# A change to a kernel

A Trainium2 kernel in raw Bass. Each change is traced through the code before it is run; then its result is given, and at the end why.

## The inputs

From the reference program:

~~~python
kernel_name = 'mk_flamingo_gated_d1_seqx_r4_a6e964'
~~~

The reference program's inputs, by name, type and shape:

~~~text
x: float32 [4, 512, 512]
ctx_1024: float32 [4, 512, 256]
g_xattn: float32 [1]
g_ffn: float32 [1]
L0_xattn_Wq: float32 [128, 256]
L0_xattn_bq: float32 [128]
L0_xattn_Wk: float32 [128, 256]
L0_xattn_bk: float32 [128]
L0_ffn_wg_router: float32 [32, 512]
L0_ffn_w_gate: float32 [32, 512, 352]
L0_ffn_w_up: float32 [32, 512, 352]
L0_ffn_w_down: float32 [32, 352, 512]
L0_ffn_ws_gate: float32 [512, 704]
L0_ffn_ws_up: float32 [512, 704]
L0_ffn_ws_down: float32 [704, 512]
~~~

## The kernel

This version passes the check below. Parts that the changes do not touch are left out, as marked.

~~~python
from contextlib import ExitStack
import concourse.bass as bass
from concourse import mybir
F32 = mybir.dt.float32
F32R = mybir.dt.float32r
BF16 = mybir.dt.bfloat16
I32 = mybir.dt.int32
ALU = mybir.AluOpType
ACT = mybir.ActivationFunctionType
AX = mybir.AxisListType.X
P = 128
EPS = 1e-5
TOPK = 6
GATE, UP, DOWN = range(3)
def gated_attention_moe(nc, x, ctx_in, g_xattn, g_ffn, Wq, bq, Wk, bk, wg_router, w_gate, w_up, w_down,
                        ws_gate, ws_up, ws_down, out):
    B, L, D = x.shape
    CX = ctx_in.shape[2]
    E, _, F = w_gate.shape
    T = B * L
    NT = T // P
    LT = L // P
    KD = D // P
# ... lines 24 to 40 left out
    RING = 3 * LT
    KS, FS = -(-HALVES * F // P), HALVES * F
    TILES = KS * B
    assert HALVES == 2 and LT == 4 and KD == 4 and D == 512 and L == 512 and NBLK == 6 and E % 2 == 0
    assert KS == 6 and FS - (KS - 1) * P == HALF and B == 4
    xn_dram = nc.dram_tensor("xn_rows", (T + P, D), F32, kind="Internal").ap()
    x_rows = x.rearrange("b l d -> (b l) d")
    ctx_rows = ctx_in.rearrange("b l d -> (b l) d")
    out_rows = out.rearrange("b l d -> (b l) d")
    with ExitStack() as stack:
        def sb(name, shape, dt=F32):
            return stack.enter_context(nc.sbuf_tensor(name, shape, dt))
        def sem(name):
            return stack.enter_context(nc.semaphore(name))
        bank = [stack.enter_context(nc.psum_tensor(f"bank{i}", [P, 512], F32)) for i in range(8)]
        x_home = ExitStack()
        x_sb = x_home.enter_context(nc.sbuf_tensor("x_sb", [P, RING, D], F32))
        x_home.close()
        ys = [sb(f"ys{j}", [P, D]) for j in range(BLK)]
        eT1 = [sb(f"eT1_{s}", [P, KD, MAIN], F32R) for s in range(2)]
        half_sum = sb("half_sum", [P, D])
        w_home = ExitStack()
        gu_hi = w_home.enter_context(nc.sbuf_tensor("gu_hi", [P, KD, 2 * FS], F32R))
        dn_hi = w_home.enter_context(nc.sbuf_tensor("dn_hi", [P, KS, D], F32R))
        low_home = ExitStack()
        gu_raw = low_home.enter_context(nc.sbuf_tensor("gu_raw", [P, KD, 2 * FS], F32))
        dn_raw = low_home.enter_context(nc.sbuf_tensor("dn_raw", [P, KS, D], F32))
        low_home.close()
        gu_lo = w_home.enter_context(nc.sbuf_tensor("gu_lo", [P, KD, 2 * FS], F32R))
        dn_lo = w_home.enter_context(nc.sbuf_tensor("dn_lo", [P, KS, D], F32R))
        w_home.close()
        e_full, e_pair, e_rest = [], [], []
        for s in range(2):
            e_full.append([sb(f"e_full{s}_{i}", [P, KD, 4 * P], F32R) for i in range(2)])
            e_pair.append([sb(f"e_pair{s}_{i}", [P, KD, P], F32R) for i in range(2)])
            e_rest.append(sb(f"e_rest{s}", [P, KD, P], F32R))
        e_down_w = [[sb(f"e_down{s}_{i}", [P, KF, D], F32R) for i in range(2)] for s in range(2)]
        h_home = ExitStack()
# ... lines 79 to 84 stand in the diff
        half_lo = sb("half_lo", [P, D])
        sb("rest_of_h", [P, (2 * KS - 1) * L - KF * 2 * MAIN - (KF + 2) * MAIN - D])
        n_home = ExitStack()
        xnT = [n_home.enter_context(nc.sbuf_tensor(f"xnT{s}", [P, KD, L], F32R)) for s in range(2)]
        n_home.close()
        eT0 = [sb(f"eT0_{s}", [P, KD, MAIN], F32R) for s in range(2)]
        sb("rest_of_xnT", [P, 2 * KD * (L - MAIN)])
        ident = sb("ident", [P, P])
        ones_bf = sb("ones_bf", [P, P], BF16)
        before = sb("before", [P, P], BF16)
# ... lines 95 to 105 left out
        def attention_memory():
            inner = ExitStack()
            def sa(name, shape, dt=F32):
                return inner.enter_context(nc.sbuf_tensor(name, shape, dt))
# ... lines 110 to 113 left out
            xl_home = ExitStack()
            A["ctxT"] = [xl_home.enter_context(nc.sbuf_tensor(f"ctxT{i}", [P, KC, L], F32R)) for i in range(2)]
            xl_home.close()
            A["xl"] = sa("xl", [P, LT, D])
            qk_home = ExitStack()
            A["qkT"] = [qk_home.enter_context(nc.sbuf_tensor(f"qkT{i}", [P, 2, L], F32R)) for i in range(2)]
            qk_home.close()
            A.update(
                attT=[sa(f"attT{i}", [P, KD, L], F32R) for i in range(2)],
                xlT=[sa(f"xlT{i}", [P, LT, KD, P], F32R) for i in range(2)],
                prob=[sa(f"prob{i}", [P, L]) for i in range(LT)],
                silu=[sa(f"silu{i}", [P, L]) for i in range(3)],
                xn=[sa(f"xn{i}", [P, D]) for i in range(2)],
# ... lines 127 to 133 left out
                neg_max=sa("neg_max", [P, LT]), psum_row=sa("psum_row", [P, LT]), r_row=sa("r_row", [P, LT]),
# ... lines 135 to 139 left out
        def expert_memory():
            inner = ExitStack()
            def sa(name, shape, dt=F32):
                return inner.enter_context(nc.sbuf_tensor(name, shape, dt))
            return inner, dict(
                raw=[sa(f"raw{p}", [P, KD if p < DOWN else KF, F if p < DOWN else D]) for p in range(3)],
                eg=[sa(f"eg{j}", [P, D]) for j in range(BLK)],
# ... lines 147 to 162 left out
        inner_a, A = attention_memory()
        inner_a.close()
        A["wqk"] = A["prob"][0][:].rearrange("p (a c) -> p a c", a=2)
# ... lines 166 to 171 stand in the diff
        eT = [eT0, eT1]
# ... lines 173 to 183 stand in the diff
        tp_hi = sem("tp_hi")
        tp_lo = sem("tp_lo")
# ... lines 186 to 188 left out
        stat_link = sem("stat_link")
        stats_done = sem("stats_done")
# ... lines 191 to 201 stand in the diff
        xn_stored = [sem(f"xn_stored{i}") for i in range(2)]
        logit_psum = sem("logit_psum")
# ... lines 204 to 268 left out
        CTX, XN = ["ctx0", "ctx1"], ["xn0", "xn1", "xn2", "xn3"]
        TURNS = [(LATER if f else FIRST) + (CTX if f < B - 1 else []) + XN for f in range(B)]
        UNITS = 4 + sum(len(names) for names in TURNS)
        def unit(f, name):
            if name[:3] == "ctx" and f == 0:
                u = int(name[3:])
            else:
                r = f - 1 if name[:3] == "ctx" else f + 1 if name == "lg" else f
                u = 4 + sum(len(names) for names in TURNS[:r]) + TURNS[r].index(name)
            return u, u % 2
# ... lines 279 to 282 left out
        wide_logits, logits_sb = bank[6], A["silu"][2]
# ... lines 284 to 298 left out
        def pass_event(eng, event, before, n=1):
# ... lines 300 to 319 left out
        block = stack.enter_context(nc.Block())
        @block.sync
        def _(sp):
            def load_ctx(b):
                sp.dma_start(A["ctx_sb"][:], ctx_rows[b * L:(b + 1) * L, :].rearrange("(t p) c -> p t c", p=P)
                             ).then_inc(ctx_loaded, 16)
            def load_x(b):
                r = b * LT % RING
                sp.dma_start(x_sb[:, r:r + LT, :],
                             x_rows[b * L:(b + 1) * L, :].rearrange("(t p) d -> p t d", p=P)).then_inc(x_in[b], 16)
            def load_shared():
                tall = lambda v: v.rearrange("(c p) f -> p c f", p=P)
                whole = (KS - 1) * P
                sp.dma_start(gu_raw[:, :, 0:FS], tall(ws_gate)).then_inc(s_raw_in[GATE], 16)
                sp.dma_start(gu_raw[:, :, KS * P:2 * FS], tall(ws_up[:, 0:whole])).then_inc(s_raw_in[UP], 16)
                sp.dma_start(gu_raw[:, :, FS:KS * P], tall(ws_up[:, whole:FS])).then_inc(s_raw_in[UP], 16)
                sp.dma_start(dn_raw[:, 0:KS - 1, :], tall(ws_down[0:whole, :])).then_inc(s_raw_in[DOWN], 16)
                sp.dma_start(dn_raw[0:HALF, KS - 1, :], ws_down[whole:FS, :]).then_inc(s_raw_in[DOWN], 16)
            def load_raw(e, p):
                src = expert_piece(e, p)
                if not (isinstance(e, int) and e == 0):
                    sp.wait_ge(w_ready, 3 * e - 2 + p)
                if p < DOWN:
                    sp.dma_start(raw[p][:], src.rearrange("(c p) f -> p c f", p=P)).then_inc(raw_in[p], 16)
                else:
                    sp.dma_start(raw[p][:, 0:KF - 1, :],
                                 src[0:(KF - 1) * P, :].rearrange("(c p) d -> p c d", p=P)).then_inc(raw_in[p], 16)
# ... lines 347 to 353 stand in the diff
                sp.wait_ge(shared_added, t + 1)
                sp.dma_start(out_rows[t * P:(t + 1) * P, :], x_tile(t)).then_inc(shared_stored, 16)
            load_ctx(0)
            sp.dma_start(A["wqk"][:, 0, :], Wq).then_inc(wqk_loaded, 16)
            sp.dma_start(A["wqk"][:, 1, :], Wk).then_inc(wqk_loaded, 16)
            sp.dma_start(A["rout"], wg_router).then_inc(wqk_loaded, 16)
            sp.dma_start(A["b_qk"][:, 0:1], bq.rearrange("(d a) -> d a", a=1)).then_inc(small_loaded, 16)
# ... lines 361 to 368 stand in the diff
                sp.dma_start(xn_dram[T + q * P // 2:T + (q + 1) * P // 2, :], A["xn"][q][0:P // 2, :]
# ... lines 370 to 377 stand in the diff
                if r + 2 < B:
                    sp.wait_ge(tp_psum, unit(r + 1, "ctx1")[0] + 1)
                    load_ctx(r + 2)
# ... lines 381 to 385 left out
                if r == 1:
                    sp.wait_ge(shared_stored, 16 * LT)
                    load_x(3)
            sp.wait_ge(attend_done, NT)
# ... lines 390 to 397 left out
            with sp.Fori(2, E) as e:
                for p in range(3):
                    load_raw(e, p)
            with sp.If(most_rows(sp) > MAIN):
                main_added(sp)
                def load_whole(e):
                    for p in range(2):
                        sp.dma_start(raw[p][:], expert_piece(e, p).rearrange("(c p) f -> p c f", p=P)
                                     ).then_inc(o_w_in, 16)
                    src = expert_piece(e, DOWN)
                    sp.dma_start(raw[DOWN][:, 0:KF - 1, :],
                                 src[0:(KF - 1) * P, :].rearrange("(c p) d -> p c d", p=P)).then_inc(o_w_in, 16)
                    sp.dma_start(raw[DOWN][0:FR, KF - 1, :], src[(KF - 1) * P:F, :]).then_inc(o_w_in, 16)
                load_whole(0)
                with sp.Fori(1, E) as e:
                    sp.wait_ge(o_down, REST * e)
                    load_whole(e)
                sp.wait_ge(o_added, 16 * REST * E)
# ... lines 416 to 421 stand in the diff
            pool.memset(ones_bf[:], 1.0).then_inc(consts_done, 1)
            pool.memset(A["minus_half"][:], -0.5).then_inc(consts_done, 1)
# ... lines 424 to 448 left out
            def inv_std(k, lo, n):
                pool.wait_ge(stats_done, k + 1)
                pool.nop(nofuse=True)
                pool.tensor_scalar(A["ve"][:, lo:lo + n], A["mv"][:, lo:lo + n, 1], EPS, None, ALU.add
                                   ).then_inc(rstd_link, 1)
                pool.tensor_scalar(A["neg_mean"][:, lo:lo + n], A["mv"][:, lo:lo + n, 0], -1.0, None, ALU.mult
# ... lines 455 to 459 left out
                pool.tensor_tensor(A["shift"][:, lo:lo + n], A["neg_mean"][:, lo:lo + n], A["rstd"][:, lo:lo + n],
                                   ALU.mult).then_inc(rstd_done, 1)
# ... lines 462 to 471 left out
            def gather(e, q, j):
                pool.nop(nofuse=True)
                pool.indirect_dma_start(out=S["eg"][j][:], out_offset=None, in_=xn_dram,
                                        in_offset=bass.IndirectOffsetOnAxis(ap=idx_of(q, j), axis=0)
                                        ).then_inc(eg_in[j], 16)
            def scatter(e, q, j):
# ... lines 478 to 480 left out
                pool.indirect_dma_start(out=out_rows, in_=ys[j][0:rows, :], in_offset=None,
                                        out_offset=bass.IndirectOffsetOnAxis(ap=add_of(q, j)[0:rows, :], axis=0),
                                        compute_op=ALU.add).then_inc(added[j], 16)
# ... lines 484 to 489 left out
            def pass_transfer(event):
                pool.nop(nofuse=True)
                pool.dma_start(S["unused"][0:1, 0:1], xn_dram[T:T + 1, 0:1]).then_inc(event, 16)
# ... lines 493 to 513 left out
            for q in range(2):
                pool.wait_ge(xn_stored[q], 16 * (1 + NT // 2))
# ... lines 516 to 527 left out
            with pool.If(most_rows(pool) > MAIN):
                main_added(pool)
                with pool.Fori(0, E) as e:
                    for j in range(REST):
# ... lines 532 to 537 left out
                        pool.indirect_dma_start(out=o_x[:], out_offset=None, in_=xn_dram,
# ... lines 539 to 542 left out
                        pool.indirect_dma_start(out=out_rows, in_=o_y[:], in_offset=None,
                                                out_offset=bass.IndirectOffsetOnAxis(ap=add_of(0, 0), axis=0),
                                                compute_op=ALU.add).then_inc(o_added, 16)
# ... lines 546 to 551 stand in the diff
                act.activation(dst, src if shape is None else shape(src), ACT.Copy).then_inc(tp_hi, 1)
            chunks = lambda v: v.rearrange("p (c t) -> p c t", t=P)
            def gate_up_hi(t):
# ... lines 555 to 560 left out
            def down_hi(k):
                if k == 0:
                    act.wait_ge(s_raw_in[DOWN], 32)
                if k < KS - 1:
                    ins = act.activation(dn_hi[:, k, :], dn_raw[:, k, :], ACT.Copy)
                else:
                    act.activation(dn_hi[0:HALF, k, :], dn_raw[0:HALF, k, :], ACT.Copy)
                    ins = act.activation(dn_hi[HALF:P, k, :], dn_raw[0:HALF, k, :], ACT.Copy)
                ins.then_inc(sw_hi_done, 1)
# ... lines 570 to 580 left out
            def ctx_hi(f, c):
                u, par = unit(f, f"ctx{c}")
                round_unit(u, par, A["ctxT"][0][:, c, :])
            def x_hi(f, lt):
                u, par = unit(f, f"x{lt}")
                round_unit(u, par, A["xlT"][0][:, lt, :, :], shape=chunks)
            def att_hi(f, mt):
                u, par = unit(f, f"att{mt}")
                round_unit(u, par, A["attT"][0][:, :, mt * P:(mt + 1) * P], shape=chunks)
            def xn_hi(f, lt):
                u, par = unit(f, f"xn{lt}")
                if lt == 0 and f:
                    act.wait_ge(gu_done, KS * f)
                round_unit(u, par, xnT[0][:, :, lt * P:(lt + 1) * P], shape=chunks)
            def qk_hi_part(f, j):
                act.wait_ge(qk_psum, 2 * f + j + 1)
                act.activation(A["qkT"][0][:, j, :], bank[2 + j][:], ACT.Identity, bias=A["b_qk"][:, j:j + 1]
                               ).then_inc(qk_hi, 1)
            def norm_x(f, lt):
                act.wait_ge(rstd_done, (1 + LT) * f + 1)
                act.activation(A["xl"][:, lt, :], x_tile(f * LT + lt), ACT.Identity, bias=A["shift"][:, lt:lt + 1],
                               scale=A["rstd"][:, lt:lt + 1]).then_inc(xl_done, 1)
            def soft(f, mt):
                act.wait_ge(max_done, f * LT + mt + 1)
                act.activation(A["prob"][mt][:], energy_bank(f, mt)[:], ACT.Exp,
                               bias=A["neg_max"][:, mt:mt + 1], accum_out=A["psum_row"][:, mt:mt + 1]
                               ).then_inc(exp_done, 1)
            def norm_prob(f, mt):
                act.wait_ge(recip_done, f * LT + mt + 1)
                act.activation(A["prob"][mt][:], A["prob"][mt][:], ACT.Copy,
# ... lines 611 to 618 stand in the diff
                act.wait_ge(wide_psum, s + 1)
                if s:
                    act.wait_ge(h_lo_done, KS * s)
                act.activation(logits_sb[:], wide_logits[:], ACT.Copy).then_inc(wide_copied, 1)
            def logits_hi(s):
                u, par = unit(s, "lg")
                act.wait_ge(tp_psum, u + 1)
# ... lines 626 to 632 left out
            def shared_silu(s, i):
# ... lines 634 to 638 left out
                if i < KS - 1:
                    act.activation(A["silu"][i % 3][:], low[:], ACT.Silu).then_inc(silu_done, 1)
                else:
                    act.activation(A["silu"][i % 3][HALF:P, :], low[0:HALF, :], ACT.Silu).then_inc(silu_done, 1)
            def shared_h_hi(s, i):
# ... lines 644 to 649 stand in the diff
            ctx_hi(0, 1)
            round_unit(2, 0, A["wqkT"][0][:].rearrange("p a c d -> p (a c) d"), shape=chunks)
            round_unit(3, 1, A["routT"][:, 0:KD, 0, :], KD * E, lambda v: v.rearrange("p (c e) -> p c e", e=E))
            act.wait_ge(small_loaded, 16 * 4)
# ... lines 654 to 671 stand in the diff
                if r:
                    copy_wide(r - 1)
                    norm_prob(r, 0)
                    norm_prob(r, 1)
                    x_hi(r, 0)
                    x_hi(r, 1)
                    soft(r, 2)
                    logits_hi(r - 1)
                    soft(r, 3)
                    shared_silu(r - 1, 0)
                    norm_x(r, 2)
                    norm_x(r, 3)
                    shared_h_hi(r - 1, 0)
                    norm_prob(r, 2)
                    norm_prob(r, 3)
# ... lines 687 to 691 left out
                    x_hi(r, 2)
                    x_hi(r, 3)
# ... lines 694 to 703 left out
                norm_x2(r, 0)
                if r == 0:
                    down_hi(0)
                    down_hi(1)
                norm_x2(r, 1)
# ... lines 709 to 714 stand in the diff
                xn_hi(r, 0)
                norm_x2(r, 2)
                if r + 1 < B:
                    qk_hi_part(r + 1, 0)
                    qk_hi_part(r + 1, 1)
                xn_hi(r, 1)
                norm_x2(r, 3)
                xn_hi(r, 2)
                if r + 1 < B:
                    norm_x(r + 1, 0)
                    norm_x(r + 1, 1)
# ... lines 726 to 734 stand in the diff
                    route_exp(r, 1)
                    route_exp(r, 2)
# ... lines 737 to 768 left out
            def act_expert(e, q, left, i):
                def silu(t, n):
# ... lines 771 to 799 left out
                def body(n, blocks):
                    silu(0, n)
# ... lines 802 to 827 left out
            with act.If(most_rows(act) > MAIN):
                main_added(act)
                with act.Fori(0, E) as e:
                    for j in range(REST):
# ... lines 832 to 835 left out
                        act.activation(S["silu"][:], bank[1][:, 0:F], ACT.Silu).then_inc(o_silu, 1)
# ... lines 837 to 850 left out
        def _(dve):
# ... lines 852 to 862 left out
            def gate_up_lo(t):
                dve.wait_ge(sw_hi_done, t + 1)
                for cols in (gate_cols(t), up_cols(t)) if t < KS - 1 else (mixed_cols,):
                    ins = dve.tensor_tensor(gu_lo[:, :, cols], gu_raw[:, :, cols], gu_hi[:, :, cols], ALU.subtract)
                ins.then_inc(sw_ready, 1)
# ... lines 868 to 892 left out
            def ctx_lo(f, c):
                u, par = unit(f, f"ctx{c}")
                rest_unit(u, par, A["ctxT"][0][:, c, :], A["ctxT"][1][:, c, :])
            def x_lo(f, lt):
                u, par = unit(f, f"x{lt}")
                rest_unit(u, par, A["xlT"][0][:, lt, :, :], A["xlT"][1][:, lt, :, :], shape=chunks)
            def att_lo(f, mt):
                u, par = unit(f, f"att{mt}")
                cols = slice(mt * P, (mt + 1) * P)
                rest_unit(u, par, A["attT"][0][:, :, cols], A["attT"][1][:, :, cols], shape=chunks)
            def xn_lo(f, lt):
                u, par = unit(f, f"xn{lt}")
# ... lines 905 to 911 stand in the diff
            def stats_x(f):
                dve.wait_ge(stat_link, bn_count[0])
                dve.nop(nofuse=True)
                for lt in range(LT):
                    ins = dve.bn_aggr(A["mv"][:, lt, :], A["stats"][:, lt, :])
                ins.then_inc(stats_done, 1)
            def qk_lo_part(f, j):
                dve.wait_ge(qk_hi, 2 * f + j + 1)
                dve.scalar_tensor_tensor(A["qkT"][1][:, j, :], bank[2 + j][:], A["b_qk"][:, j:j + 1],
                                         A["qkT"][0][:, j, :].bitcast(F32), ALU.add, ALU.subtract
                                         ).then_inc(qk_lo, 1)
            def row_max(f, mt):
                dve.wait_ge(energy_done, f * LT + mt + 1)
                dve.tensor_reduce(A["neg_max"][:, mt:mt + 1], energy_bank(f, mt)[:], AX, ALU.max, negate=True
                                  ).then_inc(max_done, 1)
            def recip(f, mt):
                dve.wait_ge(exp_done, f * LT + mt + 1)
                dve.reciprocal(A["r_row"][:, mt:mt + 1], A["psum_row"][:, mt:mt + 1]).then_inc(recip_done, 1)
            def norm_first(lt):
# ... lines 931 to 937 stand in the diff
                dve.scalar_tensor_tensor(x_tile(t), bank[2 + lt % 2][:], tanh_g[:, 0:1], x_tile(t), ALU.mult, ALU.add
                                         ).then_inc(x2_done, 1)
                dve.wait_ge(x2_done, t + 1)
                dve.nop(nofuse=True)
                dve.bn_stats(A["stats"][:, LT + lt, :], x_tile(t)).then_inc(stat_link, 1)
# ... lines 943 to 946 left out
            def logits_lo(s):
                u, par = unit(s, "lg")
                dve.wait_ge(tp_hi, u + 1)
                dve.tensor_tensor(A["logit"][:], by_tile(bank[par][:])[:, :, 0:E], A["logit_lo"][:], ALU.add
                                  ).then_inc(tp_lo, 1)
            def best_of(f, tiles):
# ... lines 953 to 961 left out
                dve.tensor_scalar(A["neg_top"][:, rows], A["top8"][:, rows, 0], -1.0, None, ALU.mult
                                  ).then_inc(top_done, len(tiles))
            def best_wide(f):
                dve.wait_ge(tp_lo, unit(f, "lg")[0] + 1)
                best_of(f, range(LT))
            def best_last(lt):
# ... lines 968 to 971 left out
                dve.tensor_tensor(A["logit"][:, lt, :], ps[:, 0:E], A["logit_lo"][:, lt, :], ALU.add
# ... lines 973 to 984 left out
            def choose_weights(f):
# ... lines 986 to 990 left out
                link(dve.tensor_tensor(A["score"][:], A["expd"][:], over_e(A["rz"]), ALU.mult))
                link(dve.tensor_tensor(A["score"][:], A["score"][:], mask_bf[:, rows, :], ALU.mult))
                link(dve.tensor_reduce(A["tsum"][:], A["score"][:], AX, ALU.add))
                link(dve.tensor_scalar(A["tsum"][:], A["tsum"][:], 1e-20, None, ALU.add))
                link(dve.reciprocal(A["trec"][:], A["tsum"][:]))
                link(dve.tensor_tensor(A["score"][:], A["score"][:], over_e(A["trec"]), ALU.mult))
# ... lines 997 to 1002 left out
            def shared_h(s, i):
                dve.wait_ge(silu_done, KS * s + i + 1)
                at, silu = 4 + 2 * (i % 2), A["silu"][i % 3]
                if i < KS - 1:
                    dve.tensor_tensor(silu[:], bank[at + 1][:], silu[:], ALU.mult).then_inc(h_done, 1)
# ... lines 1008 to 1010 left out
            def shared_h_lo(s, i):
                dve.wait_ge(h_hi_done, KS * s + i + 1)
                silu = A["silu"][i % 3]
                if i < KS - 1:
                    dve.tensor_tensor(hT_lo[:, i, :], silu[:], hT_hi[:, i, :], ALU.subtract).then_inc(h_lo_done, 1)
# ... lines 1016 to 1018 left out
            def add_shared(s, lt):
                t = s * LT + lt
                dve.wait_ge(down_done, t + 1)
                dve.scalar_tensor_tensor(x_tile(t), bank[4 + lt % 2][:], tanh_g[:, 1:2], x_tile(t),
                                         ALU.mult, ALU.add).then_inc(shared_added, 1)
            def place():
                dve.wait_ge(ranked, 1)
                for q in range(2):
                    dve.wait_ge(xn_stored[q], 16 * (1 + NT // 2))
                ranks = bank[0][:].rearrange("p (t e) -> p t e", e=E)
                others = others_from[:].rearrange("p (t a) -> p t a", a=1).to_broadcast([P, NT, E])
                link(dve.scalar_tensor_tensor(S["rank"][:], ranks, -1.0, others, ALU.mult, ALU.add))
                link(dve.tensor_tensor(S["hit"][:], ranks, S["rank"][:], ALU.subtract))
                link(dve.tensor_tensor(S["hit"][:], S["hit"][:], mask_bf[:], ALU.mult))
                link(dve.tensor_tensor(S["rank_i"][:], S["hit"][:], S["rank"][:], ALU.add))
# ... lines 1034 to 1040 left out
            def table_values(e, par):
# ... lines 1042 to 1055 left out
                dve.tensor_tensor(S["vals"][par][:, :, 0:3, :], in4, f4, ALU.mult)
                dve.tensor_tensor(S["vals"][par][:, :, 3:6, :], in4, w4, ALU.mult).then_inc(vals_done, 1)
            def finish_tables(i):
# ... lines 1059 to 1063 left out
                dve.scalar_tensor_tensor(S["t1"][:], tab[:, :, 1, :], float(P), tab[:, :, 2, :], ALU.mult, ALU.add
                                         ).then_inc(tab_link, 1)
                dve.tensor_tensor(S["u1"][:], tab[:, :, 3, 0:NBLK], tab[:, :, 4, 0:NBLK], ALU.add
# ... lines 1067 to 1072 left out
                dve.scalar_tensor_tensor(S["t2"][:], filled, neg_zero_row[:, 0:1], row, ALU.mult, ALU.add
                                         ).then_inc(tab_link, 1)
                dve.tensor_tensor(thirds(S["v1"][:]), thirds(filled), other, ALU.mult).then_inc(tab_link, 1)
                dve.wait_ge(tab_link, 6 * i + 2)
                dve.tensor_tensor(S["u2"][:], S["u1"][:], tab[:, :, 5, 0:NBLK], ALU.add).then_inc(tab_link, 1)
# ... lines 1078 to 1081 left out
                dve.tensor_scalar(S["row_tab"][:, cols], flat(S["t2"]), zero_row[:, 0:1], None, ALU.add)
                dve.wait_ge(tab_link, 6 * i + 6)
                dve.tensor_tensor(S["add_tab"][:, cols].rearrange("p (e r a) -> p e r a", r=NBLK // FULL, a=FULL),
                                  thirds(S["v2"][:]), other, ALU.add)
                dve.tensor_scalar(S["w_tab"][:, cols], flat(S["u2"]), tanh_g[:, 1:2], None, ALU.mult
                                  ).then_inc(tab_done, 1)
            def eT_lo_part(e, q, j):
                dve.wait_ge(eT_hi, BLK * e + j + 1)
                n = P if j < FULL else HALF
                src = bank[e0_bank(e, j)][:].rearrange("p (c t) -> p c t", t=P)
                cols = slice(j * P, j * P + n)
                dve.tensor_tensor(eT[q][1][:, :, cols], src[:, :, 0:n], eT[q][0][:, :, cols], ALU.subtract
# ... lines 1094 to 1127 stand in the diff
                if shared:
                    if first:
                        gate_up_lo(3)
                    x_lo(r, 0)
                    row_max(r, 2)
                    row_max(r, 3)
# ... lines 1134 to 1137 left out
                    recip(r, 2)
                    recip(r, 3)
                    if first:
                        gate_up_lo(4)
# ... lines 1142 to 1147 left out
                    if first:
                        gate_up_lo(5)
# ... lines 1150 to 1166 left out
                for lt in range(LT):
                    add_attended(r, lt)
                    if r + 1 < B:
# ... lines 1170 to 1175 stand in the diff
                    ctx_lo(r + 1, 1)
                if shared:
                    choose_weights(r - 1)
                for lt in range(LT):
                    if shared:
                        add_shared(r - 1, lt)
                    if lt == 3 and r + 1 < B:
                        recip(r + 1, 0)
                        recip(r + 1, 1)
                    xn_lo(r, lt)
                    if lt == 0 and r + 1 < B:
                        qk_lo_part(r + 1, 0)
                        qk_lo_part(r + 1, 1)
                    if lt == 2 and r + 1 < B:
                        row_max(r + 1, 0)
                        row_max(r + 1, 1)
# ... lines 1192 to 1227 left out
            def dve_expert(e, q, left, i):
                def make_eh(t, n):
                    dve.wait_ge(e_silu, 4 * e + t + 1)
                    eh = S["eh"][t][:, 0:n]
                    dve.tensor_tensor(eh, bank[GU_BANK[t][1]][:, 0:n], eh, ALU.mult).then_inc(e_h, 1)
                def add_rest(n):
                    dve.wait_ge(rest_copied, e + 1)
                    dve.tensor_tensor(S["rest"][0:HALF, 0:n], bank[REST_BANK][0:HALF, 0:n], S["part"][0:HALF, 0:n],
                                      ALU.add).then_inc(rest_added, 1)
                def make_rest(n):
                    dve.wait_ge(e_silu, 4 * e + 3)
                    dve.tensor_tensor(S["eh"][2][HALF:HALF + Q, 0:n], S["rest"][Q:2 * Q, 0:n],
                                      S["part"][Q:2 * Q, 0:n], ALU.mult).then_inc(e_h, 1)
                def make_pair(n):
                    dve.wait_ge(e_silu, 4 * e + 4)
                    dve.tensor_tensor(S["eh"][2][0:HALF, 0:n], bank[PAIR_BANK][HALF:P, 0:n],
                                      S["part"][HALF:P, 0:n], ALU.mult).then_inc(e_h, 1)
# ... lines 1245 to 1283 left out
                def four():
                    body(MAIN)
                    dve.wait_ge(half_copied, e + 1)
                    dve.tensor_tensor(half_sum[0:HALF, :], bank[Y_BANK[FULL]][0:HALF, :], half_lo[0:HALF, :], ALU.add
# ... lines 1288 to 1293 left out
            with dve.If(most_rows(dve) > MAIN):
                main_added(dve)
                with dve.Fori(0, REST * E) as q:
                    dve.wait_ge(o_silu, q + 1)
                    dve.tensor_tensor(S["h"][:], bank[2][:, 0:F], S["silu"][:], ALU.mult).then_inc(o_h, 1)
                dve.wait_ge(o_h, REST * E)
        @block.tensor
        def _(pe):
            def product(ps, lhs, rhs, start, stop):
# ... lines 1303 to 1308 stand in the diff
                    pe.wait_ge(tp_lo, u - 1)
            def turn(f, name, parts):
                u, par = unit(f, name)
                unit_free(u)
                for k, piece in enumerate(parts):
                    ins = pe.transpose(bank[par][:, k * P:(k + 1) * P], piece, ident[:])
                ins.then_inc(tp_psum, 1)
            def turn_ctx(f, c):
                pe.wait_ge(ctx_loaded, 16 * (f + 1))
                turn(f, f"ctx{c}", [A["ctx_sb"][:, t, c * P:(c + 1) * P] for t in range(LT)])
            def queries_keys(f):
                pe.wait_ge(tp_lo, unit(f, "ctx1")[0] + 1 if f else 3)
                if f:
                    pe.wait_ge(x2_done, f * LT)
                for a in range(2):
                    for c in range(KC):
                        ins = product(bank[2 + a][:], [A["wqkT"][s][:, a, c, :] for s in range(2)],
# ... lines 1326 to 1332 stand in the diff
                    pe.wait_ge(exp_done, f * LT + mt - 1)
                pe.wait_ge(qk_lo, 2 * f + 2)
# ... lines 1335 to 1341 stand in the diff
                    pe.wait_ge(x2_done, f * LT + lt - 1)
                pe.wait_ge(tp_lo, unit(f, "att3")[0] + 1)
                for c in range(KD):
                    ins = product(bank[2 + lt % 2][:], [A["xlT"][s][:, lt, c, :] for s in range(2)],
                                  [A["attT"][s][:, c, :] for s in range(2)], c == 0, c == KD - 1)
# ... lines 1347 to 1353 stand in the diff
                if lt >= 2:
                    pe.wait_ge(logit_done, lt - 1)
# ... lines 1356 to 1361 left out
                pe.wait_ge(tp_lo, unit(f, f"xn{lt}")[0] + 1)
# ... lines 1363 to 1366 left out
            def logits_wide(s):
                pe.wait_ge(tp_hi, unit(s, "xn3")[0] + 1)
# ... lines 1369 to 1371 left out
                for i in range(2):
# ... lines 1373 to 1375 left out
                    if i == 0:
                        pe.wait_ge(tp_lo, unit(s, "xn3")[0] + 1)
                ins.then_inc(wide_psum, 1)
            def turn_logits(s):
                pe.wait_ge(wide_copied, s + 1)
                turn(s, "lg", [logits_sb[:, lt * P:(lt + 1) * P] for lt in range(LT)])
            def shared_gate_up(s, i):
                g, at = KS * s + i, 4 + 2 * (i % 2)
                if i == 0:
                    pe.wait_ge(tp_lo, unit(s, "xn3")[0] + 1)
                    if s:
                        pe.wait_ge(shared_added, LT * s)
                elif i == 1 and s == B - 1:
                    pe.wait_ge(logit_done, LT)
                elif i == 1:
# ... lines 1391 to 1400 left out
            def shared_down(s, lt):
# ... lines 1402 to 1407 left out
                for k in range(KS - 1):
                    if lt == 0 and k == 0:
                        pe.wait_ge(h_lo_done, KS * s + KS - 2)
                    elif lt == 0 and k == KS - 2:
# ... lines 1412 to 1435 left out
            def fill_table(e, j, pair):
                pe.wait_ge(vals_done, e + 1)
                if j == 0:
                    if not isinstance(pair, int) or pair > 1:
                        pe.wait_ge(tab_copied, pair)
                    elif pair == 1:
# ... lines 1442 to 1445 left out
                                    S["vals"][j][:, t, :, :].rearrange("p v a -> p (v a)"),
                                    start=t == 0, stop=t == NT - 1)
# ... lines 1448 to 1453 stand in the diff
                for c in range(KC):
                    ins = pe.transpose(bank[0][:, (a * KC + c) * P:(a * KC + c + 1) * P],
                                       A["wqk"][:, a, c * P:(c + 1) * P], ident[:])
            ins.then_inc(tp_psum, 1)
            unit_free(3)
# ... lines 1459 to 1471 stand in the diff
                    logits_wide(r - 1)
                    shared_gate_up(r - 1, 0)
# ... lines 1474 to 1486 left out
                    turn_prob(r, 3)
                    shared_gate_up(r - 1, 4)
# ... lines 1489 to 1502 stand in the diff
                        energy(r + 1, 1)
                    if lt and r == B - 1:
                        logits(r, lt - 1)
            def turn_e(e, j):
# ... lines 1507 to 1512 left out
                elif j < FULL:
                    if not (isinstance(e, int) and e == 1):
                        pe.wait_ge(y_scaled, BLK * (e - 2) + j + 1)
                    elif j == 0:
# ... lines 1517 to 1673 left out
~~~

## The check

Each version is built for the chip and then run in the instruction-level simulator with its race detector on. The run must end, and the outputs must be finite and agree with the reference within bounds. A version can fail by a data race, a semaphore race, a deadlock, NaN or inf, wrong values, a read of memory that it has not written, or a refusal by the build. The simulator fills memory that was never written with NaN and refuses most reads of bytes that still belong to an earlier tile. The race detector takes semaphore waits and drains, with what follows from them, as order. Queue order serves between TensorE's matmuls and transposes, except in the row-tile case below; on another engine it does not order a compute instruction's write after an earlier compute instruction's read, whatever the distance. It also counts as data races, when nothing orders them, two engines on one PSUM bank and 32-partition quadrant, reads included; two matmuls from different row tiles of one tiling mode into one bank and quadrant; and two Pool instructions in which different Q7 cores both read or both write the same 16 partitions, the cores being counted from each operand's start partition. A wait on an engine's compute instruction covers its earlier compute instructions. Most reads of SBUF or PSUM bytes last written under another tensor's name are refused, padding included.

## Change 1, to the kernel above

~~~diff
--- before.py
+++ after.py
@@ -79,6 +79,9 @@
         hT_hi = h_home.enter_context(nc.sbuf_tensor("hT_hi", [P, KS, L], F32R))
         hT_lo = h_home.enter_context(nc.sbuf_tensor("hT_lo", [P, KS - 1, L], F32R))
         h_home.close()
+        more_home = ExitStack()
+        xn_more = more_home.enter_context(nc.sbuf_tensor("xn_more", [P, 2, D], F32))
+        more_home.close()
         ehT = sb("ehT", [P, KF, 2 * MAIN], F32R)
         eh = [sb(f"eh{i}", [P, MAIN]) for i in range(KF)]
         part, rest = sb("part", [P, MAIN]), sb("rest", [P, MAIN])
@@ -166,6 +169,7 @@
         A["rout"] = A["prob"][1][0:E, :]
         inner_e, S = expert_memory()
         inner_e.close()
+        A["dense"] = A["silu"][0][:].bitcast(BF16)
         raw = S["raw"]
         S["ehT"], S["eh"], S["part"], S["rest"] = ehT, eh, part, rest
         S["silu"], S["h"] = eh[0][:, 0:F], eh[1][:, 0:F]
@@ -173,11 +177,14 @@
         idx_of = lambda q, j: S["idx"][q][:, j:j + 1]
         add_of = lambda q, j: S["add_idx"][q][:, j:j + 1]
         x_tile = lambda t: x_sb[:, t % RING, :]
+        xn_tile = lambda f, lt: xn_more[:, lt - 2, :] if f == 0 and lt >= 2 else A["xn"][lt % 2][:]
         consts_done = sem("consts_done")
+        dense_ready = sem("dense_ready")
         iota_done = sem("iota_done")
         wqk_loaded = sem("wqk_loaded")
         small_loaded = sem("small_loaded")
         x_in = [sem(f"x_in{b}") for b in range(B)]
+        x_tile_in = [sem(f"x_tile_in{lt}") for lt in range(LT)]
         ctx_loaded = sem("ctx_loaded")
         tanh_done = sem("tanh_done")
         tp_psum = sem("tp_psum")
@@ -191,11 +198,13 @@
         rstd_link = sem("rstd_link")
         rstd_done = sem("rstd_done")
         xl_done = sem("xl_done")
+        xl_first = sem("xl_first")
         energy_done = sem("energy_done")
         max_done = sem("max_done")
         exp_done = sem("exp_done")
         recip_done = sem("recip_done")
         prob_done = sem("prob_done")
+        prob_first = sem("prob_first")
         attend_done = sem("attend_done")
         x2_done = sem("x2_done")
         xn_done = sem("xn_done")
@@ -347,7 +356,7 @@
                     sp.dma_start(raw[p][0:FR, KF - 1, :], src[(KF - 1) * P:F, :]).then_inc(raw_in[p], 16)
             def store_xn(b, lt):
                 sp.wait_ge(xn_done, b * LT + lt + 1)
-                sp.dma_start(xn_dram[(b * LT + lt) * P:(b * LT + lt + 1) * P, :], A["xn"][lt % 2][:]
+                sp.dma_start(xn_dram[(b * LT + lt) * P:(b * LT + lt + 1) * P, :], xn_tile(b, lt)
                              ).then_inc(xn_stored[lt % 2], 16)
             def store_shared(b, lt):
                 t = b * LT + lt
@@ -361,8 +370,10 @@
             sp.dma_start(A["b_qk"][:, 1:2], bk.rearrange("(d a) -> d a", a=1)).then_inc(small_loaded, 16)
             sp.dma_start(g_raw[:, 0:1], g_xattn.partition_broadcast(P)).then_inc(small_loaded, 16)
             sp.dma_start(g_raw[:, 1:2], g_ffn.partition_broadcast(P)).then_inc(small_loaded, 16)
-            load_x(0)
-            sp.wait_ge(x_in[0], 16)
+            sp.wait_ge(tp_psum, unit(0, "ctx1")[0] + 1)
+            load_ctx(1)
+            for lt in range(LT):
+                sp.wait_ge(x_tile_in[lt], 16)
             load_shared()
             sp.wait_ge(consts_done, 2)
             for q in range(2):
@@ -370,8 +381,6 @@
                              ).then_inc(xn_stored[q], 16)
             for b in range(1, 3):
                 load_x(b)
-            sp.wait_ge(tp_psum, unit(0, "ctx1")[0] + 1)
-            load_ctx(1)
             for r in range(B):
                 store_xn(r, 0)
                 store_xn(r, 1)
@@ -416,6 +425,7 @@
             main_added(sp)
         @block.gpsimd
         def _(pool):
+            pool.memset(A["dense"], 1.0).then_inc(dense_ready, 1)
             for q in range(2):
                 pool.memset(A["xn"][q][:], 0.0).then_inc(consts_done, 1)
             pool.memset(ident[:], 0.0).then_inc(consts_done, 1)
@@ -546,6 +556,8 @@
                         pool.wait_ge(o_added, 16 * (q + 1))
         @block.scalar
         def _(act):
+            for lt in range(LT):
+                act.dma_start(x_sb[:, lt, :], x_rows[lt * P:(lt + 1) * P, :]).then_inc(x_tile_in[lt], 16)
             def round_unit(u, par, dst, cols=512, shape=None):
                 act.wait_ge(tp_psum, u + 1)
                 src = bank[par][:, 0:cols]
@@ -611,8 +623,9 @@
                                scale=A["r_row"][:, mt:mt + 1]).then_inc(prob_done, 1)
             def norm_x2(f, lt):
                 act.wait_ge(rstd_done, f * (1 + LT) + 2 + lt)
-                act.wait_ge(xn_stored[lt % 2], 16 * (1 + (LT // 2) * f + lt // 2))
-                act.activation(A["xn"][lt % 2][:], x_tile(f * LT + lt), ACT.Identity,
+                if f or lt < 2:
+                    act.wait_ge(xn_stored[lt % 2], 16 * (1 + (LT // 2) * f + lt // 2))
+                act.activation(xn_tile(f, lt), x_tile(f * LT + lt), ACT.Identity,
                                bias=A["shift"][:, LT + lt:LT + lt + 1], scale=A["rstd"][:, LT + lt:LT + lt + 1]
                                ).then_inc(xn_done, 1)
             def copy_wide(s):
@@ -644,6 +657,8 @@
                 act.wait_ge(h_done, KS * s + i + 1)
                 if i == 0 and s:
                     act.wait_ge(down_done, LT * s)
+                if s == 0 and i < 2:
+                    act.wait_ge(xn_stored[i], 16 * (1 + LT // 2))
                 m = P if i < KS - 1 else HALF
                 act.activation(hT_hi[0:m, i, :], A["silu"][i % 3][0:m, :], ACT.Copy).then_inc(h_hi_done, 1)
             ctx_hi(0, 0)
@@ -654,18 +669,22 @@
             act.activation(tanh_g[:], g_raw[:], ACT.Tanh).then_inc(tanh_done, 1)
             qk_hi_part(0, 0)
             qk_hi_part(0, 1)
-            for mt in range(LT):
-                soft(0, mt)
-                if mt >= 2:
-                    x_hi(0, mt - 2)
+            norm_x(0, 0)
+            norm_x(0, 1)
+            soft(0, 0)
+            soft(0, 1)
+            x_hi(0, 0)
+            soft(0, 2)
+            x_hi(0, 1)
+            soft(0, 3)
             norm_prob(0, 0)
             norm_prob(0, 1)
             x_hi(0, 2)
             x_hi(0, 3)
-            norm_prob(0, 2)
-            norm_prob(0, 3)
             for mt in range(LT):
                 att_hi(0, mt)
+            ctx_hi(1, 0)
+            ctx_hi(1, 1)
             for t in range(KS):
                 gate_up_hi(t)
             for r in range(B):
@@ -709,6 +728,22 @@
                 if r == 0:
                     down_hi(2)
                     down_hi(3)
+                if r == 0:
+                    norm_x2(r, 2)
+                    qk_hi_part(1, 0)
+                    qk_hi_part(1, 1)
+                    xn_hi(r, 0)
+                    xn_hi(r, 1)
+                    norm_x2(r, 3)
+                    xn_hi(r, 2)
+                    xn_hi(r, 3)
+                    norm_x(1, 0)
+                    norm_x(1, 1)
+                    soft(1, 0)
+                    soft(1, 1)
+                    down_hi(4)
+                    down_hi(5)
+                    continue
                 if r + 1 < B:
                     ctx_hi(r + 1, 0)
                     ctx_hi(r + 1, 1)
@@ -726,9 +761,6 @@
                     soft(r + 1, 0)
                     soft(r + 1, 1)
                     xn_hi(r, 3)
-                    if r == 0:
-                        down_hi(4)
-                        down_hi(5)
                 else:
                     route_exp(r, 0)
                     xn_hi(r, 3)
@@ -905,7 +937,9 @@
                 cols = slice(lt * P, (lt + 1) * P)
                 rest_unit(u, par, xnT[0][:, :, cols], xnT[1][:, :, cols], shape=chunks)
             def stats_part(f, lt):
-                if lt == 0:
+                if f == 0:
+                    dve.wait_ge(x_tile_in[lt], 16)
+                elif lt == 0:
                     dve.wait_ge(x_in[f], 16)
                 dve.bn_stats(A["stats"][:, lt, :], x_tile(f * LT + lt)).then_inc(stat_link, 1)
                 bn_count[0] += 1
@@ -931,7 +965,11 @@
                 dve.wait_ge(rstd_done, 1)
                 dve.wait_ge(qk_psum, 2)
                 dve.tensor_scalar(A["xl"][:, lt, :], x_tile(lt), A["rstd"][:, lt:lt + 1], A["shift"][:, lt:lt + 1],
-                                  ALU.mult, ALU.add).then_inc(xl_done, 1)
+                                  ALU.mult, ALU.add).then_inc(xl_first, 1)
+            def norm_prob_first(mt):
+                dve.wait_ge(recip_done, mt + 1)
+                dve.tensor_scalar(A["prob"][mt][:], A["prob"][mt][:], A["r_row"][:, mt:mt + 1], None, ALU.mult
+                                  ).then_inc(prob_first, 1)
             def add_attended(f, lt):
                 t = f * LT + lt
                 dve.wait_ge(attend_done, t + 1)
@@ -1094,34 +1132,36 @@
                                   ).then_inc(eT_lo, 1)
             ctx_lo(0, 0)
             ctx_lo(0, 1)
+            stats_part(0, 0)
             rest_unit(2, 0, A["wqkT"][0][:].rearrange("p a c d -> p (a c) d"),
                       A["wqkT"][1][:].rearrange("p a c d -> p (a c) d"), shape=chunks)
             rest_unit(3, 1, A["routT"][:, 0:KD, 0, :], A["routT"][:, 0:KD, 1, :], KD * E,
                       lambda v: v.rearrange("p (c e) -> p c e", e=E))
-            for lt in range(LT):
+            for lt in range(1, LT):
                 stats_part(0, lt)
             stats_x(0)
             qk_lo_part(0, 0)
             qk_lo_part(0, 1)
-            norm_first(0)
-            norm_first(1)
+            norm_first(2)
             row_max(0, 0)
             row_max(0, 1)
+            norm_first(3)
             row_max(0, 2)
             row_max(0, 3)
-            norm_first(2)
-            norm_first(3)
             x_lo(0, 0)
             x_lo(0, 1)
             for mt in range(LT):
                 recip(0, mt)
+            norm_prob_first(2)
+            norm_prob_first(3)
             x_lo(0, 2)
             x_lo(0, 3)
             for mt in range(LT):
                 att_lo(0, mt)
+            ctx_lo(1, 0)
+            ctx_lo(1, 1)
             gate_up_lo(0)
             gate_up_lo(1)
-            gate_up_lo(2)
             dve.wait_ge(tanh_done, 1)
             for r in range(B):
                 shared, first = r > 0, r == 1
@@ -1170,6 +1210,20 @@
                         stats_part(r + 1, lt)
                     if first:
                         down_lo(2 + lt)
+                if r == 0:
+                    qk_lo_part(1, 0)
+                    qk_lo_part(1, 1)
+                    xn_lo(0, 0)
+                    xn_lo(0, 1)
+                    stats_x(1)
+                    xn_lo(0, 2)
+                    xn_lo(0, 3)
+                    row_max(1, 0)
+                    row_max(1, 1)
+                    gate_up_lo(2)
+                    recip(1, 0)
+                    recip(1, 1)
+                    continue
                 if r + 1 < B:
                     stats_x(r + 1)
                     ctx_lo(r + 1, 0)
@@ -1303,6 +1357,11 @@
                 pe.matmul(ps, lhs[0], rhs[0], start=start, stop=False)
                 pe.matmul(ps, lhs[0], rhs[1], start=False, stop=False)
                 return pe.matmul(ps, lhs[1], rhs[0], start=False, stop=stop)
+            def keep_clock(n):
+                for _ in range(n):
+                    pe.matmul(bank[7][:], A["dense"][:, 0:P], A["dense"][:, P:P + L], start=True, stop=True)
+            pe.wait_ge(dense_ready, 1)
+            keep_clock(7)
             pe.wait_ge(consts_done, 7)
             def unit_free(u):
                 if u >= 2:
@@ -1326,7 +1385,10 @@
                                       [A["ctxT"][s][:, c, :] for s in range(2)], c == 0, c == KC - 1)
                     ins.then_inc(qk_psum, 1)
             def turn_x(f, lt):
-                pe.wait_ge(xl_done, f * LT + lt + 1)
+                if f == 0 and lt >= 2:
+                    pe.wait_ge(xl_first, lt - 1)
+                else:
+                    pe.wait_ge(xl_done, f * LT + lt + 1 - (2 if f else 0))
                 turn(f, f"x{lt}", [A["xl"][:, lt, c * P:(c + 1) * P] for c in range(KD)])
             def energy(f, mt):
                 if f and mt >= 2:
@@ -1335,7 +1397,10 @@
                 product(energy_bank(f, mt)[:], [A["qkT"][s][:, 0, mt * P:(mt + 1) * P] for s in range(2)],
                         [A["qkT"][s][:, 1, :] for s in range(2)], True, True).then_inc(energy_done, 1)
             def turn_prob(f, mt):
-                pe.wait_ge(prob_done, f * LT + mt + 1)
+                if f == 0 and mt >= 2:
+                    pe.wait_ge(prob_first, mt - 1)
+                else:
+                    pe.wait_ge(prob_done, f * LT + mt + 1 - (2 if f else 0))
                 turn(f, f"att{mt}", [A["prob"][mt][:, c * P:(c + 1) * P] for c in range(KD)])
             def attend(f, lt):
                 if lt >= 2:
@@ -1347,7 +1412,7 @@
                 ins.then_inc(attend_done, 1)
             def turn_xn(f, lt):
                 pe.wait_ge(xn_done, f * LT + lt + 1)
-                turn(f, f"xn{lt}", [A["xn"][lt % 2][:, c * P:(c + 1) * P] for c in range(KD)])
+                turn(f, f"xn{lt}", [xn_tile(f, lt)[:, c * P:(c + 1) * P] for c in range(KD)])
             def logits(f, lt):
                 cols = slice(lt * P, (lt + 1) * P)
                 pe.wait_ge(tp_hi, unit(f, f"xn{lt}")[0] + 1)
@@ -1448,6 +1513,7 @@
                 ins.then_inc(tab_psum, 1)
             turn_ctx(0, 0)
             turn_ctx(0, 1)
+            keep_clock(2)
             pe.wait_ge(wqk_loaded, 16 * 3)
             unit_free(2)
             for a in range(2):
@@ -1459,13 +1525,20 @@
             for c in range(KD):
                 ins = pe.transpose(bank[1][:, c * E:(c + 1) * E], A["rout"][:, c * P:(c + 1) * P], ident[0:E, 0:E])
             ins.then_inc(tp_psum, 1)
+            keep_clock(3)
             queries_keys(0)
+            keep_clock(3)
             for mt in range(LT):
                 energy(0, mt)
             for lt in range(LT):
+                keep_clock((0, 2, 3, 3)[lt])
                 turn_x(0, lt)
             for mt in range(LT):
+                keep_clock((4, 0, 3, 3)[mt])
                 turn_prob(0, mt)
+            turn_ctx(1, 0)
+            turn_ctx(1, 1)
+            keep_clock(2)
             for r in range(B):
                 shared = r > 0
                 if shared:
@@ -1489,14 +1562,16 @@
                     shared_gate_up(r - 1, 5)
                 for lt in range(LT):
                     attend(r, lt)
-                if r + 1 < B:
+                if shared and r + 1 < B:
                     turn_ctx(r + 1, 0)
                     turn_ctx(r + 1, 1)
+                if r == 0:
+                    queries_keys(1)
                 for lt in range(LT):
                     if shared:
                         shared_down(r - 1, lt)
                     turn_xn(r, lt)
-                    if lt == 0 and r + 1 < B:
+                    if lt == 0 and shared and r + 1 < B:
                         queries_keys(r + 1)
                     if lt == 2 and r + 1 < B:
                         energy(r + 1, 0)
~~~

### Trace

1. The hunks in order.
- `xn_more` [P,2,512] F32 is placed at the start of the closed `h_home`.
- `A["dense"]` is the bf16 view of `silu[0]`. `xn_tile` sends frame 0, lt 2 and 3, to `xn_more`.
- New semaphores: `dense_ready`, `x_tile_in[4]`, `xl_first`, `prob_first`.
- SP: `store_xn` uses `xn_tile`; `load_x(0)` goes; `load_ctx(1)` moves ahead of `load_shared`.
- Pool: one memset of `dense`.
- ACT: four x loads; `norm_x2` drops a wait for frame 0, lt>=2; `shared_h_hi` gains one; frame 0 is reordered and ends in `continue`.
- DVE: per-tile x waits; `norm_first(2)`, `norm_first(3)` and `norm_prob_first(2)`, `(3)`; context 1 earlier; a frame 0 branch.
- PE: `keep_clock` into bank 7; new wait counts in `turn_x` and `turn_prob`; `turn_ctx(1,*)` and `queries_keys(1)` earlier.

2. Which bytes does `xn_more` cover? It takes 2*512*4 = 4096 bytes from the base of `hT_hi`, whose chunk is 2048 bytes. So `xn_more[:,0]` is `hT_hi[:,0]` and `xn_more[:,1]` is `hT_hi[:,1]`. `hT_lo` starts 12288 bytes in and is untouched. Each tile is fully written by `norm_x2(0,2)` or `norm_x2(0,3)`. Its readers, the store and `turn_xn`, wait on `xn_done` 3 or 4. No shared product has been written under `hT_hi` by then, so the reads see the right name.

3. Can `shared_h_hi(0,0)` overwrite a tile still being stored? `xn_stored[0]` receives 16 from the zero rows, 16 from lt 0 and 16 from lt 2. The new wait is 16*(1+2) = 48, the full sum, so partial DMA counts cannot meet it early. The next store on that semaphore, (1,0), needs `xn_done` 5, and `norm_x2(1,0)` comes later on ACT than `shared_h_hi(0,0)`. For i=1 the same sum holds with lt 3. The PE reads are covered because `xn_hi(0,2)` and `xn_hi(0,3)` waited on `tp_psum`.

4. Stores (0,0) and (0,2) can now be in flight together. Does any wait sit at 32? The only one was `norm_x2(0,2)`, now skipped. `norm_x2(0,0)` waits 16 before any row store can exist, and `norm_x2(1,0)` waits 48. No wait separates the overlapping pair.

5. x loads: `x_tile_in[lt]` has one DMA each. `stats_part(0,lt)` waits on each before `bn_stats`, and `norm_x(0,0)` waits `rstd_done` 1, which follows from `stats_done`, hence from all four loads. `x_in[0]` has lost its increment; its printed DVE wait is now reached only for f>0. `load_x(3)` reuses the slots after `shared_stored` 64.

6. Context: `load_ctx(1)` waits `tp_psum` 2, so both frame 0 turns have read `ctx_sb`. `turn_ctx(1,c)` waits `ctx_loaded` 32. SP does not block PE here, since the small loads, `wqk` and `rout` are already issued.

7. `ctxT` shares bytes with `xl`: two 2*512 tensors against 4*512. Does the early context hurt `turn_x(0,*)`? `ctx_hi(1,0)` waits for unit 12, which PE issues after all x turns. DVE's `ctx_lo` waits on that `tp_hi`. The other way, `norm_x(1,0)` follows `qk_hi_part(1,1)`, which waited `qk_psum` 4, so `queries_keys(1)` has read `ctxT`. In frame 0, ACT's `norm_x(0,0)` follows `qk_psum` 2 and DVE's `norm_first` waits for it.

8. `qkT` shares `attT[0]`. `queries_keys(1)` is issued after four attends, and `qk_hi_part(1,0)` waits for its product, so the attend reads are finished. Banks 2 and 3 are protected by `pe.wait_ge(x2_done, f * LT)` with value 4.

9. Split counters: ACT adds 2 to `xl_done` in frame 0, then 4 per frame. `turn_x(1,0)` waits 4+0+1-2 = 3, the next increment; `turn_x(3,3)` waits 14, the total. Tiles 2 and 3 wait `xl_first` 1 and 2, matching DVE's order. `prob_done` and `prob_first` have the same arithmetic. `norm_prob_first(2)` waits `recip_done` 3; each reciprocal waited for its exp, and the wait covers the scalar `r_row` written by the same engine. The fp32 in-place `tensor_scalar` is legal.

10. Pool rewrites `rstd` and `shift` columns 0:4 for frame 1. Are ACT's new readers `norm_x(0,0)` and `(0,1)` finished? Pool waits `stats_done` from `stats_x(1)`; DVE had waited on `tp_hi` for x units, incremented after them on ACT.

11. Frame 0 unit order: x 4-7, att 8-11, ctx 12-13, xn 14-17. PE, ACT and DVE all visit them in this order. A cycle in the first part? `turn_x(0,2)` needs `tp_lo` 5, so `x_hi(0,0)` after `soft(0,1)`; that needs `max_done` 2, and DVE makes it before `x_lo(0,0)`. `soft(0,3)` needs `row_max(0,3)`, also before `x_lo(0,0)`. `recip(0,3)` follows. None closes a loop.

12. A cycle in the tail? `qk_lo_part(1,0)` waits for ACT after `norm_x2(0,2)`, which needs `rstd_done` 4; all `add_attended` calls precede it on DVE. `turn_xn(0,2)` needs `xn_lo(0,0)`, fed by `turn_xn(0,0)`. `energy(1,0)` needs `qk_lo` 4, given earlier. `norm_x(1,0)` needs `rstd_done` 6 from `stats_x(1)`, before `xn_lo(0,2)`. `row_max`, `soft`, then `recip` run forward. The queues drain.

13. The two `continue` branches: does work vanish? ACT's branch lists both `xn_hi` pairs, `norm_x2(0,2)`, `norm_x2(0,3)`, `qk_hi_part`, `norm_x`, `soft` and `down_hi(4)`, `down_hi(5)`. DVE's keeps `stats_x(1)`, four `xn_lo`, `row_max`, `recip`. `gate_up_lo(2)` stays between 1 and 3, so `sw_ready` keeps its order. Some later lines of each loop are left out.

14. `dense`: 1024 bf16 columns, of which 640 are read, all set before `dense_ready`. `shared_silu(0,0)` overwrites `silu[0]` only after a frame 0 shared product; its wait lines are left out, but its `low` input comes from PE after the last `keep_clock`. The matmul is bf16, 512 columns, one bank.

15. Bank 7: is another engine reading it during `keep_clock`? Printed frame 0 uses are banks 0, 1, 2 and 3; gate/up reaches 7 only in r=1, after the fillers on PE. The definition of `energy_bank(0,mt)` is left out. Four energies are issued without the wait on `exp_done`, so four banks serve them, and softmax reads overlap fillers. If one were bank 7 this would collide; no printed line shows it.

16. Weighing: no printed line yields a certain fault. The riskiest access is the `hT_hi` write over `xn_more`, closed by `act.wait_ge(xn_stored[i], 16 * (1 + LT // 2))`. What stays open is the hidden bank choice for the first energies, which would be a data race. The forecast is a pass.

Verdict before the run: it passes the check (chance of passing: 82 in 100).

### Result

The version passed the check. It also gave the right result on a Trainium2 chip.

## Why change 1 passed

A near version failed with a data race:

~~~text
RaceCondition: Single-core race (core 0)
WRITE(xn0) without proper synchronization with prior op READ(xn0) which is PE instruction #176, but this WRITE is only synchronized with PE instructions through #151.
Prior Instruction I-5228 :  PE Matmult wait:S[tp_lo]>=13 out=[dt.float32@bank0_set:[[512, 128], [1, 128]]] in=[dt.float32@ident_set:[[128, 128], [1, 128]], dt.float32@xn0_set:[[512, 128], [1, 128]]] start_tensor_calc=True stop_tensor_calc=True is_transpose=True tile_size=(128, 128) tile_position=(0, 0) 
[cut]
~~~

From that version to this one:

~~~diff
--- before.py
+++ after.py
@@ -80,4 +80,7 @@
         hT_lo = h_home.enter_context(nc.sbuf_tensor("hT_lo", [P, KS - 1, L], F32R))
         h_home.close()
+        more_home = ExitStack()
+        xn_more = more_home.enter_context(nc.sbuf_tensor("xn_more", [P, 2, D], F32))
+        more_home.close()
         ehT = sb("ehT", [P, KF, 2 * MAIN], F32R)
         eh = [sb(f"eh{i}", [P, MAIN]) for i in range(KF)]
@@ -175,4 +178,5 @@
         add_of = lambda q, j: S["add_idx"][q][:, j:j + 1]
         x_tile = lambda t: x_sb[:, t % RING, :]
+        xn_tile = lambda f, lt: xn_more[:, lt - 2, :] if f == 0 and lt >= 2 else A["xn"][lt % 2][:]
         consts_done = sem("consts_done")
         dense_ready = sem("dense_ready")
@@ -353,5 +357,5 @@
             def store_xn(b, lt):
                 sp.wait_ge(xn_done, b * LT + lt + 1)
-                sp.dma_start(xn_dram[(b * LT + lt) * P:(b * LT + lt + 1) * P, :], A["xn"][lt % 2][:]
+                sp.dma_start(xn_dram[(b * LT + lt) * P:(b * LT + lt + 1) * P, :], xn_tile(b, lt)
                              ).then_inc(xn_stored[lt % 2], 16)
             def store_shared(b, lt):
@@ -620,6 +624,7 @@
             def norm_x2(f, lt):
                 act.wait_ge(rstd_done, f * (1 + LT) + 2 + lt)
-                act.wait_ge(xn_stored[lt % 2], 16 * (1 + (LT // 2) * f + lt // 2))
-                act.activation(A["xn"][lt % 2][:], x_tile(f * LT + lt), ACT.Identity,
+                if f or lt < 2:
+                    act.wait_ge(xn_stored[lt % 2], 16 * (1 + (LT // 2) * f + lt // 2))
+                act.activation(xn_tile(f, lt), x_tile(f * LT + lt), ACT.Identity,
                                bias=A["shift"][:, LT + lt:LT + lt + 1], scale=A["rstd"][:, LT + lt:LT + lt + 1]
                                ).then_inc(xn_done, 1)
@@ -653,4 +658,6 @@
                 if i == 0 and s:
                     act.wait_ge(down_done, LT * s)
+                if s == 0 and i < 2:
+                    act.wait_ge(xn_stored[i], 16 * (1 + LT // 2))
                 m = P if i < KS - 1 else HALF
                 act.activation(hT_hi[0:m, i, :], A["silu"][i % 3][0:m, :], ACT.Copy).then_inc(h_hi_done, 1)
@@ -1406,5 +1413,5 @@
             def turn_xn(f, lt):
                 pe.wait_ge(xn_done, f * LT + lt + 1)
-                turn(f, f"xn{lt}", [A["xn"][lt % 2][:, c * P:(c + 1) * P] for c in range(KD)])
+                turn(f, f"xn{lt}", [xn_tile(f, lt)[:, c * P:(c + 1) * P] for c in range(KD)])
             def logits(f, lt):
                 cols = slice(lt * P, (lt + 1) * P)
~~~

The weak point is ACT's new frame 0 order: `norm_x2(r, 2)` now stands before `xn_hi(r, 0)`. `xn_hi(r, 0)` waits on `tp_psum` for the transpose of `xn0`. While it came first, as in the kernel before the change, it ordered the rewrite of `xn0` after PE's read. With the new order and the old buffer, only `xn_stored` guards the write, and that proves the DMA's read, not PE's.

The near version shows this. Its message names a write of `xn0` against PE #176, a transpose waiting `S[tp_lo]>=13`. `unit_free` waits `u - 1`, so u = 14, which is `turn_xn(0, 0)`. The message as shown cuts off the writer, but the printed code leaves `norm_x2(0, 2)`: `norm_x2(0, 0)` comes before that transpose, and the writes of `xn0` in later frames follow `xn_hi(0, 0)` on ACT. The write was ordered only through PE #151.

Here `xn_tile` gives `xn_more[:, lt - 2, :]` for frame 0, lt 2 and 3, so those writes leave `xn0` and `xn1` alone. Frame 1's rewrite of `xn0` follows `xn_hi(0, 0)` on ACT.

The new buffer lies over `hT_hi` chunks 0 and 1. Its stores are covered by `act.wait_ge(xn_stored[i], 16 * (1 + LT // 2))`, which is 48, and its transposes by `xn_hi(0, 2)` and `xn_hi(0, 3)`. The rule, that a DMA's completion does not by itself order PE's read, comes from the check and the message.

The trace in hindsight. The forecast was right, but the main hazard was not asked about: no step tests `norm_x2(0, 2)` moved ahead of `xn_hi(0, 0)` against PE's read of `xn0`. Steps 2 and 3 decided the pass, with 4096 bytes, 12288 bytes and the wait of 48 all recounting correctly; they close the reuse of `xn_more`. In step 4, "The only one was `norm_x2(0,2)`" holds for `xn_stored[0]`; `norm_x2(0, 3)` had its own 32 on `xn_stored[1]`. Steps 13 to 15 rested partly on left-out lines. The clean run settles step 15's doubt: no unordered access met the fillers in bank 7.

To carry over. When a write into a reused buffer is moved ahead of another instruction on its engine, check whether that instruction's wait was what ordered each reader of the old contents; a wait for the DMA store does not by itself cover the TensorE transpose of the same tile.
